# Two-layer transformer: biased multi-head attention, Sinkhorn routing, mixture of experts

A Trainium2 kernel in raw Bass, and a series of changes to it. Each change is traced through the code, then its result is given.

`Queues` records one instruction list per engine, and each instruction waits for semaphore counts of the earlier marks passed to it; `Ring` hands out buffer slots together with the marks of their last readers. In `attention` the loop runs over (head group, batch) pairs, eight key tiles and four heads. TensorE writes scores into one of three PSUM slots, VectorE adds the reversed bias row when there are tables, and ScalarE stores the exponential in a `probs` slot. One key tile later `queue_pv` multiplies those slots by `m.v` into the accumulator `O`; after the eighth tile `O` is copied to `o_sb`, and `finish` transposes and normalises it. Two versions of attention are built, one with a fixed shift and one with row maxima, and a flag computed from a score bound selects between them.

## The inputs

The reference program's inputs, by name, type and shape:

~~~text
L0_attn_x: float32 [4, 1024, 256]
L0_attn_wq_c: float32 [256]
L0_attn_wq_b: float32 [256]
L0_attn_wk_c: float32 [256]
L0_attn_wk_b: float32 [256]
L0_attn_wv_c: float32 [256]
L0_attn_wv_b: float32 [256]
L0_attn_wo_c: float32 [256]
L0_attn_wo_b: float32 [256]
L0_ffn_gate_W: float32 [8, 256]
L0_ffn_W_gate: float32 [8, 1024, 256]
L0_ffn_W_up: float32 [8, 1024, 256]
L0_ffn_W_down: float32 [8, 256, 1024]
L1_attn_w_in: float32 [256, 768]
L1_attn_w_gate: float32 [256, 512]
L1_attn_b_gate: float32 [512]
L1_attn_amplitudes: float32 [16, 21]
L1_attn_sharpness: float32 [16, 21]
L1_attn_offsets: float32 [16, 21]
L1_ffn_weight_fp8: float32 [256, 256]
L1_ffn_bias: float32 [256]
L1_ffn_input_scale: float32 [1]
L1_ffn_weight_scale: float32 [1]
~~~

## The kernel

This version passes the check below. Parts that the changes do not touch are left out, as marked.

~~~python
import numpy as np
from contextlib import ExitStack
import concourse.bass as bass
from concourse import mybir
FP32 = mybir.dt.float32
BF16 = mybir.dt.bfloat16
FP32R = mybir.dt.float32r
I32 = mybir.dt.int32
ALU = mybir.AluOpType
ACT = mybir.ActivationFunctionType
AX = mybir.AxisListType
P = 128
B, S, D = 4, 1024, 256
N = B * S
NT = N // P
BT = S // P
DC = D // P
H, HD = 16, 16
GH = 4
NG = H // GH
VW = HD + 1
EXPERTS, F = 8, 1024
FC = F // P
LN_EPS = 1e-5
SINKHORN_EPS, SINKHORN_ITERS = 0.05, 20
MOE_TILES = 2 * NT + EXPERTS - 1
SCORE_SCALE = HD ** -0.5
HALF = 512
Q_SLOTS = (0, 0, 0, 1, 1, 2)
K_SLOTS = (0, 1, 2, 0, 1, 0)
QK_ROWS = len(Q_SLOTS) * HD
MAX_PARTS = 3
FAST_RANGE = 60.0
TINY = 1.1754944e-38
class Done:
    def __init__(self, sem, step):
        self.sem, self.step, self.needed, self.value = sem, step, False, None
class Sem:
    def __init__(self, handle):
        self.handle, self.marks = handle, []
    def mark(self, step=1):
        done = Done(self, step)
        self.marks.append(done)
        return done
    def number(self):
        count = 0
        for done in self.marks:
            if done.needed or done.step > 1:
                count += done.step
                done.value = count
class Queues:
    ENGINES = ("tensor", "vector", "scalar", "gpsimd", "sync")
    def __init__(self, nc, ctx, name="main"):
        self.nc, self.ctx, self.name = nc, ctx, name
        self.steps = {e: [] for e in self.ENGINES}
        self.done = {e: Sem(ctx.enter_context(nc.semaphore(f"{name}_{e}_done"))) for e in self.ENGINES}
        self.lanes = {}
        self.branches = []
    def _queue(self, engine, emit, after, done):
        waits = []
        for a in after:
            if a is not None:
                a.needed = True
                waits.append(a)
        self.steps[engine].append((emit, waits, done))
        return done
    def pe(self, emit, *after):
        return self._queue("tensor", emit, after, self.done["tensor"].mark())
    def dve(self, emit, *after):
        return self._queue("vector", emit, after, self.done["vector"].mark())
    def act(self, emit, *after):
        return self._queue("scalar", emit, after, self.done["scalar"].mark())
    def pool(self, emit, *after):
        return self._queue("gpsimd", emit, after, self.done["gpsimd"].mark())
    def lane(self, name):
        if name not in self.lanes:
            self.lanes[name] = Sem(self.ctx.enter_context(self.nc.semaphore(f"{self.name}_{name}")))
        return self.lanes[name]
    def dma(self, lane, out, in_, *after, queue="sync"):
        done = self.lane(lane).mark(16)
        return self._queue(queue, lambda e: e.dma_start(out, in_), after, done)
    def dma_by(self, queue, lane, emit, *after):
        return self._queue(queue, emit, after, self.lane(lane).mark(16))
    def load_tables(self, name):
        self.steps["scalar"].append((lambda e: e.preload_act_table_set(name), [], None))
    def either(self, flag, if_set, if_clear):
        self.branches += [if_set, if_clear]
        for name in self.ENGINES:
            def emit(eng, name=name):
                is_set = eng.value_load(flag, min_val=0, max_val=1)
                with eng.If(is_set > 0):
                    if_set.play(eng, name)
                with eng.If(is_set < 1):
                    if_clear.play(eng, name)
            self.steps[name].append((emit, [], None))
    def barrier(self):
        arrived = [self._queue(e, lambda eng: eng.drain(), (), self.done[e].mark()) for e in self.ENGINES]
        arrived += [lane.marks[-1] for lane in self.lanes.values() if lane.marks]
        for e in self.ENGINES:
            self._queue(e, None, arrived, None)
    def number(self):
        for sem in [*self.done.values(), *self.lanes.values()]:
            sem.number()
        for branch in self.branches:
            branch.number()
    def play(self, eng, name):
        waited = {}
        for emit, waits, done in self.steps[name]:
            for w in waits:
                if waited.get(w.sem, 0) < w.value:
                    eng.wait_ge(w.sem.handle, w.value)
                    waited[w.sem] = w.value
            if emit is not None:
                instruction = emit(eng)
                if done is not None and (done.needed or done.step > 1):
                    instruction.then_inc(done.sem.handle, done.step)
    def emit(self):
        self.number()
        block = self.ctx.enter_context(self.nc.Block())
        block.tensor(lambda eng: self.play(eng, "tensor"))
        block.vector(lambda eng: self.play(eng, "vector"))
        block.scalar(lambda eng: self.play(eng, "scalar"))
        block.gpsimd(lambda eng: self.play(eng, "gpsimd"))
        block.sync(lambda eng: self.play(eng, "sync"))
LN_EXP = "natural_log_exp_and_others"
class Ring:
    def __init__(self, n):
        self.n, self.at, self.readers = n, 0, [()] * n
    def take(self):
        slot = self.at
        self.at = (slot + 1) % self.n
        return slot, self.readers[slot]
    def free(self, slot, *readers):
        self.readers[slot] = readers
class Arena:
    def __init__(self, nc):
        self.nc, self.stack = nc, ExitStack()
    def __call__(self, name, shape, dtype=FP32):
        return self.stack.enter_context(self.nc.sbuf_tensor(name, shape, dtype))
    def close(self):
        self.stack.close()
class Machine:
    pass
def make_constants(m):
    q, sb = m.q, m.keep
    m.ident = sb("ident", [P, P])
    m.ident16 = sb("ident16", [P, P], BF16)
    m.ones = sb("ones", [P, P])
    m.head_ones = sb("head_ones", [P, P // HD], BF16)
    m.ones16 = sb("ones16", [P, P // HD], BF16)
    m.before = sb("before", [P, P])
    z = q.pool(lambda e: e.memset(m.ident[:, :], 0.0))
    z16 = q.pool(lambda e: e.memset(m.ident16[:, :], 0.0))
    o = q.pool(lambda e: e.memset(m.ones[:, :], 1.0))
    o16 = q.pool(lambda e: e.memset(m.ones16[:, :], 1.0))
    i1 = q.pool(lambda e: e.affine_select(out=m.ident[:, :], in_=m.ident[:, :], compare_op=ALU.not_equal,
                                          fill=1.0, base=0, pattern=[[-1, P]], channel_multiplier=1), z)
    i2 = q.pool(lambda e: e.affine_select(out=m.ident16[:, :], in_=m.ident16[:, :],
# ... lines 159 to 168 left out
    m.constants = q.pool(lambda e: e.memset(m.ones16[:, :], 1.0), i1, i2, h2, b1)
def across(row, parts):
    return bass.AP(tensor=row.tensor, offset=row.offset, ap=[[0, parts], *[list(x) for x in row.ap]])
def layernorm(m, w, x, xn, *ready, factor=None):
    q = m.q
    stats, mv, v, y, t = w["stats"], w["mv"], w["v"], w["y"], w["t"]
    marks = [q.dve(lambda e, i=i: e.bn_stats(stats[:, i, :], x[:, i, :]), *ready) for i in range(BT)]
    marks = [q.dve(lambda e, i=i: e.bn_aggr(mv[:, i, :], stats[:, i, :]), marks[i]) for i in range(BT)]
    v1 = q.dve(lambda e: e.tensor_scalar(v[:, :], mv[:, :, 1], LN_EPS, None, ALU.add), marks[-1])
# ... lines 178 to 182 left out
    a = q.dve(lambda e: e.tensor_tensor(y[:, :], y[:, :], t[:, :], ALU.mult), a)
    if factor is not None:
        a = q.dve(lambda e: e.tensor_scalar(y[:, :], y[:, :], factor, None, ALU.mult), a)
    for i in range(BT):
        last = q.dve(lambda e, i=i: e.tensor_scalar(xn[:, i, :], x[:, i, :], mv[:, i, 0:1], y[:, i:i + 1],
                                                    ALU.subtract, ALU.mult), a)
    return last
def layernorm_scratch(sb, name):
    return {"stats": sb(name + "stats", [P, BT, 6]), "mv": sb(name + "mv", [P, BT, 2]),
            "v": sb(name + "v", [P, BT]), "y": sb(name + "y", [P, BT]), "t": sb(name + "t", [P, BT])}
def transpose_batch(m, ring, src, dst, ready, dst_free=()):
    q = m.q
    out = []
    for c in range(DC):
        slot, free = ring.take()
        ps = m.psum[:, slot * S:(slot + 1) * S]
        for t in range(BT):
            tr = q.pe(lambda e, t=t, c=c, ps=ps: e.transpose(ps[:, t * P:(t + 1) * P],
                                                             src[:, t, c * P:(c + 1) * P], m.ident[:, :]),
                      ready, m.constants, *free)
        cp = q.act(lambda e, c=c, ps=ps: e.activation(dst[:, c, :], ps, ACT.Copy), tr, *dst_free)
        ring.free(slot, cp)
        out.append(cp)
    return out
def project(m, layer, open_batch, weights, biases, parts):
    q, nc = m.q, m.nc
    sb = Arena(nc)
    n = f"L{layer}_"
    w = [sb(n + f"w{i}", [P, DC, D]) for i in range(3)]
    b_qk = sb(n + "b_qk", [P, 2, DC])
    b_v = sb(n + "b_v", [P, D])
    x = sb(n + "x", [P, 2, BT, D])
    xn = sb(n + "xn", [P, 2, BT, D])
    xT = sb(n + "xT", [P, 2, DC, S])
    split = [sb(n + f"part{i}", [P, 2, S], BF16) for i in range(3)]
    rest = sb(n + "rest", [P, 2, S])
    square = sb(n + "square", [P, 2, S], BF16)
    lnw = layernorm_scratch(sb, n)
    nmax = m.norms
    got_w = [q.dma(n + "w_in", w[i][:, :, :], weights[i].rearrange("(c p) n -> p c n", p=P), queue="scalar")
             for i in range(3)][-1]
    if biases is None:
        zb = q.dve(lambda e: e.memset(b_qk[:, :, :], 0.0))
        zv = q.dve(lambda e: e.memset(b_v[:, :], 0.0))
        bias_ready = (zb, zv)
    else:
        for i in range(2):
            last = q.dma(n + "b_in", b_qk[:, i, :], biases[i], queue="scalar")
        last = q.dma(n + "b_in", b_v[:, :], across(biases[2], P), queue="scalar")
        bias_ready = (last,)
    ones_in = q.pool(lambda e: e.memset(m.v[:, :, :], 1.0))
    ring = Ring(4)
    x_ring, xT_ring, part_ring, rest_ring, square_ring = Ring(2), Ring(2), Ring(2), Ring(2), Ring(2)
    def fetch(b):
        xs, free = x_ring.take()
        return xs, open_batch(b, xs, x[:, xs, :, :], free)
    def normalise(fetched):
        xs, combine = fetched
        got, kept = combine()
        return xs, kept, layernorm(m, lnw, x[:, xs, :, :], xn[:, xs, :, :], got)
    def turn(xs, kept, normed):
        ts, t_free = xT_ring.take()
        made = transpose_batch(m, ring, xn[:, xs, :, :], xT[:, ts, :, :], normed, t_free)
        x_ring.free(xs, *made, *kept)
        return ts, made
# ... lines 248 to 250 left out
    for b in range(B):
# ... lines 252 to 254 left out
        for op in range(2):
            for c in range(DC):
                slot, free = ring.take()
                ps = m.psum[:, slot * S:(slot + 1) * S]
                for j in range(S // HALF):
                    for k in range(DC):
                        mm = q.pe(lambda e, op=op, c=c, j=j, k=k, ps=ps, ts=ts: e.matmul(
                            ps[:, j * HALF:(j + 1) * HALF], w[op][:, k, c * P:(c + 1) * P],
                            xT[:, ts, k, j * HALF:(j + 1) * HALF], start=(k == 0), stop=(k == DC - 1)),
                            got_w, *made, *free)
                bias = b_qk[:, op, c:c + 1]
                s, s_free = part_ring.take()
                hi = q.act(lambda e, s=s, ps=ps, bias=bias: e.activation(split[0][:, s, :], ps, ACT.Identity,
                                                                         bias=bias), mm, *bias_ready, *s_free)
                z, z_free = square_ring.take()
                sq = q.act(lambda e, z=z, s=s: e.activation(square[:, z, :], split[0][:, s, :], ACT.Square),
                           hi, *z_free)
                r, r_free = rest_ring.take()
                rs = q.dve(lambda e, s=s, r=r, ps=ps, bias=bias: e.scalar_tensor_tensor(
                    out=rest[:, r, :], in0=ps, scalar=bias, in1=split[0][:, s, :], op0=ALU.add,
                    op1=ALU.subtract), hi, *r_free)
                ring.free(slot, rs)
                mid = q.act(lambda e, s=s, r=r: e.activation(split[1][:, s, :], rest[:, r, :], ACT.Copy), rs)
                low = q.pool(lambda e, s=s, r=r: e.tensor_tensor(split[2][:, s, :], rest[:, r, :],
                                                                 split[1][:, s, :], ALU.subtract), mid, *s_free)
                rest_ring.free(r, low)
                sent = [q.dma(n + f"part_out{s}", parts[op, i, b, c * P:(c + 1) * P, :], split[i][:, s, :], done)
                        for i, done in enumerate((hi, mid, low))][-1]
                part_ring.free(s, sent, sq)
                def norms(op=op, c=c, b=b, z=z, sq=sq):
                    nslot, n_free = ring.take()
                    nps = m.psum[0:P // HD, nslot * S:(nslot + 1) * S]
                    for j in range(S // HALF):
                        nm = q.pe(lambda e, j=j: e.matmul(
                            nps[:, j * HALF:(j + 1) * HALF], m.head_ones[:, :],
                            square[:, z, j * HALF:(j + 1) * HALF], start=True, stop=True), sq, *n_free)
                    square_ring.free(z, nm)
                    mx = q.dve(lambda e: e.reduce_max(nmax[:, op, c * B + b:c * B + b + 1], nps, AX.X), nm)
                    ring.free(nslot, mx)
                if waiting:
                    waiting.pop(0)()
                waiting.append(norms)
        if b + 1 < B:
            ahead = turn(*normal)
        if b + 2 < B:
            fetched = fetch(b + 2)
        for half in range(2):
            slot, free = ring.take()
            ps = m.psum[:, slot * S:(slot + 1) * S]
            for i in range(BT // 2):
                t = half * (BT // 2) + i
                for k in range(DC):
                    mm = q.pe(lambda e, i=i, t=t, k=k, ps=ps, ts=ts: e.matmul(
                        ps[:, i * D:(i + 1) * D], xT[:, ts, k, t * P:(t + 1) * P], w[2][:, k, :],
                        start=(k == 0), stop=(k == DC - 1)), *free)
# ... lines 310 to 321 left out
def load_tokens(m, x_dram):
    src = x_dram.rearrange("(b t p) d -> b p t d", p=P, t=BT)
    def open_batch(b, slot, x, free):
        got = m.q.dma(f"x_in{slot}", x, src[b, :, :, :], *free)
        return lambda: (got, ())
    return open_batch
def score_bound(m, layer, table_range):
# ... lines 329 to 331 left out
    a = q.dve(lambda e: e.reduce_max(s[0:H // DC, 8:9], s[0:H // DC, 0:DC * B], AX.X), a)
    t = q.pe(lambda e: e.transpose(m.psum[0:1, 0:H // DC], s[0:H // DC, 8:9],
                                   m.ident[0:H // DC, 0:H // DC]), a)
    a = q.dve(lambda e: e.reduce_max(s[0:1, 9:10], m.psum[0:1, 0:H // DC], AX.X), t)
    a = q.dve(lambda e: e.tensor_scalar(s[0:1, 9:10], s[0:1, 9:10], 1e-12, 1e15, ALU.max, ALU.min), a)
    a = q.act(lambda e: e.activation(s[0:1, 9:10], s[0:1, 9:10], ACT.Ln), a)
    a = q.act(lambda e: e.activation(s[0:1, 10:11], s[0:1, 9:10], ACT.Exp, scale=0.5), a)
    a = q.dve(lambda e: e.tensor_scalar(s[0:1, 10:11], s[0:1, 10:11], 1.01 * SCORE_SCALE, None, ALU.mult), a)
    if table_range is not None:
        hi = q.dve(lambda e: e.tensor_tensor(s[0:1, 11:12], s[0:1, 10:11], table_range[:, 0:1], ALU.add), a)
        lo = q.dve(lambda e: e.tensor_tensor(s[0:1, 12:13], s[0:1, 10:11], table_range[:, 1:2], ALU.add), a)
    else:
        hi = q.dve(lambda e: e.tensor_copy(s[0:1, 11:12], s[0:1, 10:11]), a)
        lo = q.dve(lambda e: e.tensor_copy(s[0:1, 12:13], s[0:1, 10:11]), a)
    a = q.dve(lambda e: e.tensor_tensor(s[0:1, 13:14], s[0:1, 11:12], s[0:1, 12:13], ALU.add), hi, lo)
    flag = q.dve(lambda e: e.tensor_scalar(m.flag[0:1, 0:1], s[0:1, 13:14], FAST_RANGE, None, ALU.is_le), a)
    b = q.pe(lambda e: e.matmul(m.psum[:, HALF:HALF + 1], m.ones[0:1, :], s[0:1, 11:12], start=True, stop=True), a)
    c = q.dve(lambda e: e.tensor_scalar(m.shift[:, 0:1], m.psum[:, HALF:HALF + 1], -1.0, None, ALU.mult), b)
    return flag, c
def attention(m, layer, parts, tables, om, order, row_max):
    q, nc = m.q, m.nc
    sb = Arena(nc)
    n = f"A{layer}{'r' if row_max else 'f'}_"
    rows = QK_ROWS + MAX_PARTS if row_max else QK_ROWS
    qa = sb(n + "qa", [P, 2, GH, S], BF16)
    ka = sb(n + "ka", [P, 2, GH, S], BF16)
    n_probs = 8
    probs = sb(n + "probs", [P, n_probs, S])
    o_sb = sb(n + "o_sb", [P, 2, S])
    rec = sb(n + "rec", [P, 2, BT, GH])
    TW = 2 * S - P
    if tables is not None:
        bias = sb(n + "bias", [P, 1 if row_max else 2, GH, TW])
        if row_max:
            mirrored = sb(n + "mirrored", [P, 1, GH, TW])
    s_ring, p_ring, qk_ring, o_ring, t_ring = Ring(3), Ring(n_probs), Ring(2), Ring(2), Ring(1 if row_max else 2)
    O = m.psum[:, 3 * S:4 * S]
    o_free = ()
    src = parts.rearrange("o i b (h d) t -> o i b d h t", d=HD)
    q.load_tables(LN_EXP)
    if row_max:
        nm = sb(n + "nm", [P, GH * BT])
        rm = sb(n + "rm", [GH * BT, P])
        rmp = sb(n + "rmp", [GH * BT, MAX_PARTS, P], BF16)
        one = q.pool(lambda e: e.memset(ka[QK_ROWS:P, :, :, :], 1.0))
    def load(g, b):
        s, free = qk_ring.take()
        for op, slots, dst in ((0, Q_SLOTS, qa), (1, K_SLOTS, ka)):
            for r, part in enumerate(slots):
                got = q.dma(n + f"qk_in{s}", dst[r * HD:(r + 1) * HD, s, :, :],
                            src[op, part, b, :, g * GH:(g + 1) * GH, :], *free)
        return s, got
    def load_table(g):
        s, free = t_ring.take()
        for i in range(GH):
            for which, dst in enumerate((bias, mirrored) if row_max else (bias,)):
                row = tables[which, g * GH + i, :]
                got = q.dma(n + f"bias_in{s}", dst[:, s, i, :],
                            bass.AP(tensor=row.tensor, offset=row.offset, ap=[[1, P], [1, TW]]), *free)
        return s, got
    todo = []
    def finish(g, b, os_, moved):
        slot, free = s_ring.take()
        ps = m.psum[:, slot * S:(slot + 1) * S]
        for t in range(BT):
            tr = q.pe(lambda e, t=t, os_=os_, ps=ps: e.transpose(
                ps[:, t * P:(t + 1) * P], o_sb[:, os_, t * P:(t + 1) * P], m.ident[:, :]), moved, *free)
        v = ps.rearrange("p (t i c) -> p t i c", i=GH, c=P // GH)
        rc = q.dve(lambda e, v=v, os_=os_: e.reciprocal(rec[:, os_, :, :], v[:, :, :, HD]), tr)
        r = rec[:, os_, :, :]
        r = bass.AP(tensor=r.tensor, offset=r.offset, ap=[*[list(a) for a in r.ap], [0, HD]])
        nr = q.dve(lambda e, v=v, r=r, g=g, b=b: e.tensor_tensor(
            om[:, b * BT:(b + 1) * BT, g * GH * HD:(g + 1) * GH * HD].rearrange("p t (i d) -> p t i d", d=HD),
            v[:, :, :, 0:HD], r, ALU.mult), rc)
        s_ring.free(slot, nr)
        o_ring.free(os_, nr)
    def find_row_max(b, s, got, t_slot, t_got):
        for i in range(GH):
            for t in range(BT):
                slot, free = s_ring.take()
                ps = m.psum[:, slot * S:(slot + 1) * S]
                for j in range(S // HALF):
                    mm = q.pe(lambda e, i=i, t=t, j=j, ps=ps: e.matmul(
                        ps[:, j * HALF:(j + 1) * HALF], qa[0:QK_ROWS, s, i, t * P:(t + 1) * P],
                        ka[0:QK_ROWS, s, i, j * HALF:(j + 1) * HALF], start=True, stop=True), got, *free)
                if tables is not None:
                    row = mirrored[:, t_slot, i, P * t:P * t + S][:, ::-1]
                    mm = q.dve(lambda e, ps=ps, row=row: e.scalar_tensor_tensor(
                        out=ps, in0=ps, scalar=SCORE_SCALE, in1=row, op0=ALU.mult, op1=ALU.add), mm, t_got)
                mx = q.dve(lambda e, i=i, t=t, ps=ps: e.tensor_reduce(
                    out=nm[:, i * BT + t:i * BT + t + 1], in_=ps, axis=AX.X, op=ALU.max, negate=True), mm)
                s_ring.free(slot, mx)
        if tables is not None:
            mx = q.dve(lambda e: e.tensor_scalar(nm[:, :], nm[:, :], 1.0 / SCORE_SCALE, None, ALU.mult), mx)
        slot, free = s_ring.take()
        ps = m.psum[:, slot * S:(slot + 1) * S]
        tr = q.pe(lambda e: e.transpose(ps[0:GH * BT, 0:P], nm[:, :], m.ident[:, :]), mx, *free)
        a = q.dve(lambda e: e.tensor_copy(rmp[:, 0, :], ps[0:GH * BT, 0:P]), tr)
        a = q.dve(lambda e: e.tensor_tensor(rm[:, :], ps[0:GH * BT, 0:P], rmp[:, 0, :], ALU.subtract), a)
        s_ring.free(slot, a)
        a = q.dve(lambda e: e.tensor_copy(rmp[:, 1, :], rm[:, :]), a)
        a = q.dve(lambda e: e.tensor_tensor(rmp[:, 2, :], rm[:, :], rmp[:, 1, :], ALU.subtract), a)
        for i in range(MAX_PARTS):
            row = QK_ROWS + i
            got = q.dma(n + "max_in", qa[row:row + 1, s, :, :].rearrange("a h t -> a (h t)"),
                        rmp[:, i, :], a)
        q.dve(lambda e: e.memset(rm[:, 0:1], 0.0), got)
        return got
    groups = list(order)
    loads = {0: load(*groups[0])}
    table_of, tables_at = {}, {}
    if tables is not None:
        table_of[groups[0][0]] = load_table(groups[0][0])
    quads = []
    state = {}
    def queue_pv(j):
        nonlocal o_free
        g, b, kt, slots, exps = quads[0]
        for i in range(GH):
            h = g * GH + i
            pv = q.pe(lambda e, i=i, j=j, h=h, kt=kt, b=b, sl=slots[i]: e.matmul(
                O[32 * i:32 * (i + 1), j * HALF:(j + 1) * HALF],
                m.v[:, b * BT + kt, h * VW:h * VW + 32], probs[:, sl, j * HALF:(j + 1) * HALF],
                start=(kt == 0), stop=(kt == BT - 1)), *exps, *(o_free if kt == 0 else ()))
        if j == 0:
            return
        quads.pop(0)
        for sl in slots:
            p_ring.free(sl, pv)
        if kt == BT - 1:
            os_, free = o_ring.take()
            if tables is None:
                moved = q.dve(lambda e, os_=os_: e.tensor_copy(o_sb[:, os_, :], O), pv, *free)
            else:
                moved = q.act(lambda e, os_=os_: e.activation(o_sb[:, os_, :], O, ACT.Copy), pv, *free)
            o_free = (moved,)
            todo.append([g, b, os_, moved])
    def drain():
        while quads:
            for j in range(S // HALF):
                queue_pv(j)
        while todo:
            finish(*todo.pop(0))
    for at, (g, b) in enumerate(groups):
        s, got = loads.pop(at)
        ready = (got,)
        t_slot = None
        if tables is not None:
            if g not in table_of:
                table_of[g] = load_table(g)
            t_slot, t_got = table_of[g]
        if row_max:
            drain()
            ready = (got, find_row_max(b, s, got, t_slot, t_got if tables is not None else None), one)
        for kt in range(BT):
            slots, exps = [], []
            for i in range(GH):
                slot, free = s_ring.take()
                ps = m.psum[:, slot * S:(slot + 1) * S]
                for j in range(S // HALF):
                    mm = q.pe(lambda e, i=i, j=j, kt=kt, s=s, ps=ps: e.matmul(
                        ps[:, j * HALF:(j + 1) * HALF], ka[0:rows, s, i, kt * P:(kt + 1) * P],
                        qa[0:rows, s, i, j * HALF:(j + 1) * HALF], start=True, stop=True), *ready, *free)
                sl, p_free = p_ring.take()
                shift = {} if row_max else {"bias": m.shift[:, 0:1]}
                if tables is None:
                    ex = q.act(lambda e, sl=sl, ps=ps, shift=shift: e.activation(
                        probs[:, sl, :], ps, ACT.Exp, scale=SCORE_SCALE, **shift), mm, *p_free)
                    s_ring.free(slot, ex)
                else:
                    row = bias[:, t_slot, i, P * kt:P * kt + S][:, ::-1]
                    biased = q.dve(lambda e, sl=sl, ps=ps, row=row: e.scalar_tensor_tensor(
                        out=probs[:, sl, :], in0=ps, scalar=SCORE_SCALE, in1=row, op0=ALU.mult, op1=ALU.add),
                        mm, t_got, *p_free)
                    s_ring.free(slot, biased)
                    ex = q.act(lambda e, sl=sl, shift=shift: e.activation(
                        probs[:, sl, :], probs[:, sl, :], ACT.Exp, **shift), biased)
                slots.append(sl)
                exps.append(ex)
                if i >= 2 and quads:
                    queue_pv(i - 2)
                if i == 3 and kt == 2 and todo:
                    finish(*todo.pop(0))
            quads.append((g, b, kt, slots, exps))
            if kt == 0 and at + 1 < len(groups):
                loads[at + 1] = load(*groups[at + 1])
                g1 = groups[at + 1][0]
                if tables is not None and not row_max and g1 not in table_of:
                    table_of[g1] = load_table(g1)
        qk_ring.free(s, mm)
        if tables is not None and not any(x[0] == g for x in groups[at + 1:]):
            t_ring.free(t_slot, biased)
    drain()
    q.barrier()
    sb.close()
def widen(ap, n):
    return bass.AP(tensor=ap.tensor, offset=ap.offset, ap=[*[list(a) for a in ap.ap], [0, n]])
def repeat(ap, n):
    a = [list(x) for x in ap.ap]
    return bass.AP(tensor=ap.tensor, offset=ap.offset, ap=[a[0], [0, n], *a[1:]])
def close_first_attention(m, om, x_dram, wo_dram, bo_dram, gate_dram, x1_dram, rows_dram, la):
    q = m.q
    sb = Arena(m.nc)
    wo = sb("wo", [P, DC, D])
    bo = sb("bo", [P, D])
    gate = sb("gate", [P, DC, EXPERTS])
    x = sb("c_x", [P, 3, BT, D])
    x1 = sb("c_x1", [P, 3, BT, D])
    omT = sb("c_omT", [P, 2, DC, S])
    xn1 = sb("c_xn1", [P, NT, D])
    xnT = sb("c_xnT", [P, 2, DC, S])
    lnw = layernorm_scratch(sb, "c_")
    q.dma("close_w", wo[:, :, :], wo_dram.rearrange("(c p) n -> p c n", p=P))
    q.dma("close_w", bo[:, :], across(bo_dram, P))
    got_w = q.dma("close_w", gate[:, :, :], gate_dram.rearrange("(c p) n -> p c n", p=P))
    ring = Ring(4)
    x_ring, x1_ring, omT_ring, xnT_ring = Ring(3), Ring(3), Ring(2), Ring(2)
    x_src = x_dram.rearrange("(b t p) d -> b p t d", p=P, t=BT)
    x1_dst = x1_dram.rearrange("(b t p) d -> b p t d", p=P, t=BT)
    def open_batch(b):
        s, free = x_ring.take()
        got = q.dma(f"c_x_in{s}", x[:, s, :, :], x_src[b, :, :, :], *free)
        biased = q.pool(lambda e, s=s: e.tensor_tensor(x[:, s, :, :], x[:, s, :, :], repeat(bo[:, :], BT),
                                                       ALU.add), got, got_w)
        o, o_free = omT_ring.take()
        r, r_free = x1_ring.take()
        made = transpose_batch(m, ring, om[:, b * BT:(b + 1) * BT, :], omT[:, o, :, :], None, o_free)
        for half in range(2):
            slot, free = ring.take()
            ps = m.psum[:, slot * S:(slot + 1) * S]
            for i in range(BT // 2):
                t = half * (BT // 2) + i
                for k in range(DC):
                    mm = q.pe(lambda e, i=i, t=t, k=k, ps=ps, o=o: e.matmul(
                        ps[:, i * D:(i + 1) * D], omT[:, o, k, t * P:(t + 1) * P], wo[:, k, :],
                        start=(k == 0), stop=(k == DC - 1)), *made, got_w, *free)
            t0 = half * (BT // 2)
            added = q.dve(lambda e, s=s, r=r, half=half, t0=t0, ps=ps: e.tensor_tensor(
                x1[:, r, t0:t0 + BT // 2, :], ps.rearrange("p (t d) -> p t d", d=D),
                x[:, s, half * (BT // 2):(half + 1) * (BT // 2), :], ALU.add), mm, biased, *r_free)
            ring.free(slot, added)
        omT_ring.free(o, mm)
        x_ring.free(s, added)
        normed = layernorm(m, lnw, x1[:, r, :, :], xn1[:, b * BT:(b + 1) * BT, :], added)
        x1_ring.free(r, normed, q.dma(f"x1_out{r}", x1_dst[b, :, :, :], x1[:, r, :, :], added))
        q.dma("rows_out", rows_dram.rearrange("(p t) d -> p t d", p=P)[:, b * BT:(b + 1) * BT, :],
              xn1[:, b * BT:(b + 1) * BT, :], normed)
        return normed
    def route_batch(b, normed):
# ... lines 581 to 584 left out
        for t in range(BT):
            for k in range(DC):
                mm = q.pe(lambda e, t=t, k=k, ps=ps, o=o: e.matmul(
                    ps[:, t * EXPERTS:(t + 1) * EXPERTS], xnT[:, o, k, t * P:(t + 1) * P], gate[:, k, :],
                    start=(k == 0), stop=(k == DC - 1)), *made, *free)
# ... lines 590 to 595 left out
    for b in range(B):
        if b + 2 < B:
            opened.append(open_batch(b + 2))
        route_batch(b, opened[b])
    q.barrier()
    sb.close()
def sinkhorn(m, la, pi, beside):
# ... lines 603 to 605 left out
    E = EXPERTS
# ... lines 607 to 619 left out
    for _ in range(SINKHORN_ITERS):
        next(beside, None)
        a = q.dve(lambda e: e.reduce_max(mx[:, :], la[:, :, :], AX.X), a)
        a = q.dve(lambda e: e.tensor_tensor(la[:, :, :], la[:, :, :], widen(mx[:, :], E), ALU.subtract), a)
        a = q.act(lambda e: e.activation(ex[:, :, :], la[:, :, :], ACT.Exp), a)
        a = q.dve(lambda e: e.reduce_sum(sm[:, :], ex[:, :, :], AX.X), a)
        a = q.act(lambda e: e.activation(sm[:, :], sm[:, :], ACT.Ln), a)
        a = q.dve(lambda e: e.tensor_tensor(la[:, :, :], la[:, :, :], widen(sm[:, :], E), ALU.subtract), a)
        a = q.dve(lambda e: e.reduce_max(cm[:, :], by_expert, AX.X), a)
        a = q.pe(lambda e: e.transpose(ps_t, cm[:, :], m.ident[:, :]), a)
        a = q.dve(lambda e: e.reduce_max(gm[:, :], ps_t, AX.X), a)
        a = q.dve(lambda e: e.tensor_scalar(dg[:, :], m.ident[0:E, 0:E], gm[:, 0:1], None, ALU.mult), a)
# ... lines 632 to 643 left out
W_BUFS = 2
AHEAD = W_BUFS + 1
def route(m, pi, slots, tokens, plan):
    q = m.q
    sb = Arena(m.nc)
    E = EXPERTS
# ... lines 650 to 670 left out
    J = MOE_TILES
# ... lines 672 to 756 left out
    T = m.psum[:, 2 * HALF:2 * HALF + MOE_TILES]
# ... lines 758 to 795 left out
EXPERT, SECOND, THIRD, FOURTH, IS_NEW, BUFFER, OTHER_BUFFER = range(7)
ROW_BUFS = 6
def experts(m, tokens, plan, weights, rows_dram, queue_y):
    q = m.q
    sb = Arena(m.nc)
    WIDE = 2 * DC * F + FC * D
    DOWN_AT = 2 * DC * F
# ... lines 803 to 811 left out
    J = MOE_TILES
    GU = m.psum[:, 0:2 * F].rearrange("p (a f) -> p a f", a=2)
    HT = m.psum[:, 2 * F:3 * F]
    XT = m.psum[:, 3 * F:3 * F + DC * P]
    Y = m.psum[:, 3 * F + HALF:3 * F + HALF + D]
    x_ring, xT_ring, y_ring = Ring(ROW_BUFS), Ring(2), Ring(2)
    buffer_of = {}
    def planned(eng, row, j):
        return eng.value_load(plan[0:1, row, j:j + 1], min_val=0, max_val=(1 if row == IS_NEW else
                                                                           W_BUFS - 1 if row >= BUFFER else
                                                                           EXPERTS - 1))
    def fetch_first(row, buf, a, b, lane, *after):
        return q.dma_by("sync", lane, lambda e: e.dma_start(
            w_raw[:, buf, a:b], weights[bass.ds(planned(e, row, 0), 1), :, a:b].rearrange("e p n -> p (e n)")),
            *after)
    def fetch(j, cond, after):
        def emit(e):
            only_if = {"cond": planned(e, IS_NEW, j) > 0} if cond else {}
            return e.dma_start(w_raw[:, bass.ds(planned(e, OTHER_BUFFER, j), 1), :],
                               weights[bass.ds(planned(e, FOURTH, j), 1), :, :].rearrange("e p n -> p e n"),
                               **only_if)
        return q.dma_by("sync", "weights_in", emit, after)
    def high_part(j, a, b, got, *free, flag=None, is_set=1):
        got.needed = True
        def emit(e):
            buf = bass.ds(planned(e, OTHER_BUFFER, j), 1)
            is_new = planned(e, IS_NEW, j if flag is None else flag)
            with e.If(is_new > 0 if is_set else is_new < 1):
                e.wait_ge(got.sem.handle, got.value)
                e.activation(w_high[:, buf, a:b].bitcast(FP32R), w_raw[:, buf, a:b], ACT.Copy)
            return e.drain()
        return q.act(emit, *free)
    def low_part(j, high, flag=None, is_set=1):
        def emit(e):
            buf = bass.ds(planned(e, OTHER_BUFFER, j), 1)
            is_new = planned(e, IS_NEW, j if flag is None else flag)
            with e.If(is_new > 0 if is_set else is_new < 1):
                e.tensor_tensor(w_low[:, buf, :].bitcast(FP32R), w_raw[:, buf, :], w_high[:, buf, :], ALU.subtract)
            return e.drain()
        return q.pool(emit, high)
    def load_rows(j):
        s, free = x_ring.take()
        return s, q.dma_by("gpsimd", f"rows_in{s}", lambda e: e.indirect_dma_start(
            out=x[:, s, :], out_offset=None, in_=rows_dram,
            in_offset=bass.IndirectOffsetOnAxis(ap=tokens[:, j:j + 1], axis=0)), *free)
# ... lines 857 to 869 left out
    def buffer(e, j):
        if j not in buffer_of:
            buffer_of[j] = planned(e, BUFFER, j)
        return buffer_of[j]
    def wait_for_weights(j):
        usual = None if j == 1 else split_done["second"] if j == 2 else split_done[j - 2]
        late = split_done[j - 1]
        def emit(e):
            with e.If(buffer(e, j) != buffer(e, j - 1)):
                if usual is not None:
                    e.wait_ge(usual.sem.handle, usual.value)
                    with e.If(buffer(e, j - 1) != buffer(e, j - 2)):
                        e.wait_ge(late.sem.handle, late.value)
                else:
                    e.wait_ge(late.sem.handle, late.value)
# ... lines 885 to 887 left out
        q.steps["tensor"].append((emit, [], None))
    def product(j, out, left, at, n, start, stop, ready, free):
        for i, (part, w) in enumerate(((0, w_high), (0, w_low), (1, w_high))):
            def emit(e, part=part, w=w, i=i):
                moving = w[:, bass.ds(buffer(e, j), 1), at:at + n].rearrange("p a n -> p (a n)")
                return e.matmul(out, left[part].bitcast(FP32R), moving.bitcast(FP32R),
                                start=start and i == 0, stop=stop and i == 2)
            mm = q.pe(emit, *ready, *free)
        return mm
    def up_product(j, which, o, ready, free):
        for half in range(F // HALF):
            for c in range(DC):
                mm = product(j, GU[:, which, half * HALF:(half + 1) * HALF],
                             (xT[:, o, 0, c, :], xT[:, o, 1, c, :]), (which * DC + c) * F + half * HALF, HALF,
                             c == 0, c == DC - 1, ready, free)
        return mm
    def turn_hidden(done):
        nonlocal HT_free, hid_free
        for f in range(FC):
            tr = q.pe(lambda e, f=f: e.transpose(HT[:, f * P:(f + 1) * P], hid[:, f * P:(f + 1) * P],
                                                 m.ident[:, :]), done, *HT_free)
        hid_free = (tr,)
        high, low = (hT[:, i, :, :].rearrange("p f n -> p (f n)") for i in range(2))
        h = q.act(lambda e: e.activation(high.bitcast(FP32R), HT, ACT.Copy), tr, *hT_free)
        l = q.dve(lambda e: e.tensor_tensor(low.bitcast(FP32R), HT, high, ALU.subtract), h)
        HT_free = (l,)
        return l
    def down(j, ready):
        nonlocal Y_free, hT_free
        for f in range(FC):
            mm = product(j, Y, (hT[:, 0, f, :], hT[:, 1, f, :]), DOWN_AT + f * D, D, f == 0, f == FC - 1, ready, Y_free)
        hT_free = (mm,)
        o, free = y_ring.take()
        cp = q.act(lambda e: e.activation(y[:, o, :], Y, ACT.Copy), mm, *free)
        Y_free = (cp,)
        y_ring.free(o, q.dma(f"y_out{o}", queue_y[j * P:(j + 1) * P, :], y[:, o, :], cp, queue="scalar"))
        return mm
# ... lines 925 to 989 left out
    def combine(b, slot, x, got, gathered):
        for k in range(2):
            r, here = gathered[k]
            for i in range(BT):
                t = b * BT + i
                done = q.dve(lambda e, k=k, r=r, i=i, t=t, x=x: e.scalar_tensor_tensor(
                    out=x[:, i, :], in0=rows[k][:, r, i, :], scalar=pi[:, t, k:k + 1], in1=x[:, i, :],
                    op0=ALU.mult, op1=ALU.add), here, got)
            rings[k].free(r, done)
            got = done
        return done, (q.dma(f"x2_out{slot}", x2_dst[b, :, :, :], x, done),)
    return open_batch
def bias_tables(m, sb, amplitudes, sharpness, offsets, tables_dram, table_range):
# ... lines 1003 to 1005 left out
    R = H * terms // groups
    W = 2 * S
# ... lines 1008 to 1042 left out
    L = W - 1
# ... lines 1044 to 1081 left out
    def fetch(b):
        s, free = x_ring.take()
        return s, q.dma(f"x2_in{s}", x[:, s, :, :], x2_src[b, :, :, :], *free)
# ... lines 1085 to 1162 left out
def build_program(nc, ctx, t, out_dram):
# ... lines 1164 to 1166 left out
    m.psum = ctx.enter_context(nc.psum_tensor("psum", [P, 8 * HALF], FP32))[:, :]
    def scratch(name, shape, dtype=FP32):
        return nc.dram_tensor(name, shape, dtype, kind="Internal").ap()
# ... lines 1170 to 1181 left out
    slots = m.keep("slots", [P, 2, NT], I32)
    def attend(layer, om, tables, order):
        main = m.q
        paths = []
        for row_max in (False, True):
            m.q = Queues(nc, ctx, f"a{layer}{'rowmax' if row_max else 'shift'}")
            attention(m, layer, parts, tables, om, order, row_max)
            paths.append(m.q)
        m.q = main
        main.either(m.flag[0:1, 0:1], *paths)
        main.barrier()
        main.load_tables(LN_EXP)
# ... lines 1194 to 1226 left out
def kernel(**inputs):
# ... lines 1228 to 1232 left out
    def circulant(c):
        n = np.arange(D)
        return c[(n[None, :] - n[:, None]) % D]
    def by_chunk(v):
        return v.reshape(-1, P).T
    def by_rows(v):
        return v.reshape(3, -1).T
    def expert_rows(wg, wu, wd):
        up = [w.transpose(0, 2, 1).reshape(EXPERTS, DC, P, F).transpose(0, 2, 1, 3).reshape(EXPERTS, P, -1)
              for w in (wg, wu)]
        down = wd.transpose(0, 2, 1).reshape(EXPERTS, FC, P, D).transpose(0, 2, 1, 3).reshape(EXPERTS, P, -1)
        return np.concatenate([*up, down], axis=2)
# ... lines 1245 to 1261 left out
    for name, value in laid.items():
        value = np.ascontiguousarray(value)
        arrays[f"in_{name}"] = value
        tensors[name] = nc.dram_tensor(f"in_{name}", value.shape, mybir.dt.from_np(value.dtype),
                                       kind="ExternalInput").ap()
    out = nc.dram_tensor("out_x", [N, D], FP32, kind="ExternalOutput").ap()
# ... lines 1268 to 1272 left out
~~~

## The check

Each version is built for the chip and then run in the instruction-level simulator with its race detector on. The run must end, and the outputs must be finite and agree with the reference within bounds. A version can fail by a data race (a PSUM bank conflict among them), a semaphore race, a deadlock, NaN or inf, wrong values, a read of memory that it has not written, or a refusal by the build. The simulator fills memory that was never written with NaN and refuses most reads of bytes that still belong to an earlier tile.

## Change 1, to the kernel above

~~~diff
--- before.py
+++ after.py
@@ -204,6 +204,8 @@
         ring.free(slot, cp)
         out.append(cp)
     return out
+PE_BIASED = (5, 6, 7)
+PARTS_FROM = P * PE_BIASED[0]
 def project(m, layer, open_batch, weights, biases, parts):
     q, nc = m.q, m.nc
     sb = Arena(nc)
@@ -355,16 +357,20 @@
     rows = QK_ROWS + MAX_PARTS if row_max else QK_ROWS
     qa = sb(n + "qa", [P, 2, GH, S], BF16)
     ka = sb(n + "ka", [P, 2, GH, S], BF16)
-    n_probs = 8
+    n_probs, n_out = (8, 2) if tables is None or row_max else (7, 1)
     probs = sb(n + "probs", [P, n_probs, S])
-    o_sb = sb(n + "o_sb", [P, 2, S])
-    rec = sb(n + "rec", [P, 2, BT, GH])
+    o_sb = sb(n + "o_sb", [P, n_out, S])
+    rec = sb(n + "rec", [P, n_out, BT, GH])
     TW = 2 * S - P
     if tables is not None:
         bias = sb(n + "bias", [P, 1 if row_max else 2, GH, TW])
         if row_max:
             mirrored = sb(n + "mirrored", [P, 1, GH, TW])
-    s_ring, p_ring, qk_ring, o_ring, t_ring = Ring(3), Ring(n_probs), Ring(2), Ring(2), Ring(1 if row_max else 2)
+        else:
+            bias_parts = sb(n + "bias_parts", [P, 2, TW - PARTS_FROM])
+            ident_r = sb(n + "ident_r", [P, P])
+            ident_ready = q.dve(lambda e: e.tensor_copy(ident_r[:, :].bitcast(FP32R), m.ident[:, :]))
+    s_ring, p_ring, qk_ring, o_ring, t_ring = Ring(3), Ring(n_probs), Ring(2), Ring(n_out), Ring(1 if row_max else 2)
     O = m.psum[:, 3 * S:4 * S]
     o_free = ()
     src = parts.rearrange("o i b (h d) t -> o i b d h t", d=HD)
@@ -389,6 +395,14 @@
                 got = q.dma(n + f"bias_in{s}", dst[:, s, i, :],
                             bass.AP(tensor=row.tensor, offset=row.offset, ap=[[1, P], [1, TW]]), *free)
         return s, got
+    def split_bias(t_slot, got, free):
+        b0 = bias[:, t_slot, 0, PARTS_FROM:TW]
+        h = q.dve(lambda e: e.tensor_scalar(bias_parts[:, 0, :].bitcast(FP32R), b0, 1.0 / SCORE_SCALE, None,
+                                            ALU.mult), got, *free)
+        return q.dve(lambda e: e.scalar_tensor_tensor(
+            out=bias_parts[:, 1, :].bitcast(FP32R), in0=b0, scalar=1.0 / SCORE_SCALE, in1=bias_parts[:, 0, :],
+            op0=ALU.mult, op1=ALU.subtract), h)
+    parts_of, parts_free = None, ()
     todo = []
     def finish(g, b, os_, moved):
         slot, free = s_ring.take()
@@ -480,6 +494,8 @@
             if g not in table_of:
                 table_of[g] = load_table(g)
             t_slot, t_got = table_of[g]
+            if not row_max and parts_of != g:
+                parts_of, parts_got = g, split_bias(t_slot, t_got, parts_free)
         if row_max:
             drain()
             ready = (got, find_row_max(b, s, got, t_slot, t_got if tables is not None else None), one)
@@ -488,13 +504,24 @@
             for i in range(GH):
                 slot, free = s_ring.take()
                 ps = m.psum[:, slot * S:(slot + 1) * S]
+                by_pe = tables is not None and not row_max and i == 0 and kt in PE_BIASED
                 for j in range(S // HALF):
-                    mm = q.pe(lambda e, i=i, j=j, kt=kt, s=s, ps=ps: e.matmul(
+                    mm = q.pe(lambda e, i=i, j=j, kt=kt, s=s, ps=ps, by_pe=by_pe: e.matmul(
                         ps[:, j * HALF:(j + 1) * HALF], ka[0:rows, s, i, kt * P:(kt + 1) * P],
-                        qa[0:rows, s, i, j * HALF:(j + 1) * HALF], start=True, stop=True), *ready, *free)
+                        qa[0:rows, s, i, j * HALF:(j + 1) * HALF], start=True, stop=not by_pe), *ready, *free)
+                    for part in range(2 if by_pe else 0):
+                        to = P * kt + S - j * HALF - PARTS_FROM
+                        mm = q.pe(lambda e, j=j, ps=ps, part=part, to=to: e.matmul(
+                            ps[:, j * HALF:(j + 1) * HALF], ident_r[:, :].bitcast(FP32R),
+                            bias_parts[:, part, to - HALF:to][:, ::-1].bitcast(FP32R), start=False,
+                            stop=(part == 1)), parts_got, ident_ready)
+                if by_pe:
+                    parts_free = (mm,)
+                if i >= 2 and quads:
+                    queue_pv(i - 2)
                 sl, p_free = p_ring.take()
                 shift = {} if row_max else {"bias": m.shift[:, 0:1]}
-                if tables is None:
+                if tables is None or by_pe:
                     ex = q.act(lambda e, sl=sl, ps=ps, shift=shift: e.activation(
                         probs[:, sl, :], ps, ACT.Exp, scale=SCORE_SCALE, **shift), mm, *p_free)
                     s_ring.free(slot, ex)
@@ -508,8 +535,6 @@
                         probs[:, sl, :], probs[:, sl, :], ACT.Exp, **shift), biased)
                 slots.append(sl)
                 exps.append(ex)
-                if i >= 2 and quads:
-                    queue_pv(i - 2)
                 if i == 3 and kt == 2 and todo:
                     finish(*todo.pop(0))
             quads.append((g, b, kt, slots, exps))
~~~

The change adds part of one head's bias on the tensor engine, using identity matmuls over `bias_parts`, reduces `n_probs` and `n_out` on the table path, and calls `queue_pv` before `p_ring.take`. Two things are to be checked: whether every reused `probs` slot has its PV readers recorded by `p_ring.free` before it is taken, and whether the `bias_parts` matmuls add the same reversed bias columns into `ps`.

On the table path with `row_max` false, `n_probs` is 7 and a key tile takes four slots. Tile 0 takes 0 to 3, and tile 1 takes 4, 5 and 6 for heads 0 to 2. At head 3 the moved line first runs `queue_pv(1)`, which calls `p_ring.free(sl, pv)` on 0 to 3; then `p_ring.take` returns slot 0 with that `pv`. Every slot returns seven takes later: head 0's to head 3 of the next tile, the others to the tile after. Both follow the free. Matmuls complete in program order, as the Trainium skill's TensorE page states, so the last `pv` covers the quad.

In the VectorE form, column c of half j receives bias column P\*kt + S - 1 - 512j - c. `bias_parts` begins at column 640, and its reversed slice ending at `to` selects the same column. `to` runs from 512 to 1280, the buffer's width. Up to rounding, the two parts sum to bias / `SCORE_SCALE`, which `scale=SCORE_SCALE` undoes, and `start=False` makes both parts add to the scores. The next `split_bias` waits for `parts_free`, the last of these matmuls. The single `o_sb` slot is taken at kt 0 of the following group and freed by `finish` at kt 2, before the next take one group later.

Verdict: it passes the check.

Result: the version passed the check.

## Change 2, on top of change 1

~~~diff
--- before.py
+++ after.py
@@ -357,20 +357,22 @@
     rows = QK_ROWS + MAX_PARTS if row_max else QK_ROWS
     qa = sb(n + "qa", [P, 2, GH, S], BF16)
     ka = sb(n + "ka", [P, 2, GH, S], BF16)
-    n_probs, n_out = (8, 2) if tables is None or row_max else (7, 1)
+    n_probs, n_out = (8, 2) if tables is None or row_max else (8, 1)
     probs = sb(n + "probs", [P, n_probs, S])
     o_sb = sb(n + "o_sb", [P, n_out, S])
     rec = sb(n + "rec", [P, n_out, BT, GH])
     TW = 2 * S - P
     if tables is not None:
-        bias = sb(n + "bias", [P, 1 if row_max else 2, GH, TW])
+        n_tables = GH if row_max else 2 * GH - 1
+        bias = sb(n + "bias", [P, n_tables, TW])
+        t_ring = Ring(n_tables)
         if row_max:
-            mirrored = sb(n + "mirrored", [P, 1, GH, TW])
+            mirrored = sb(n + "mirrored", [P, n_tables, TW])
         else:
             bias_parts = sb(n + "bias_parts", [P, 2, TW - PARTS_FROM])
             ident_r = sb(n + "ident_r", [P, P])
             ident_ready = q.dve(lambda e: e.tensor_copy(ident_r[:, :].bitcast(FP32R), m.ident[:, :]))
-    s_ring, p_ring, qk_ring, o_ring, t_ring = Ring(3), Ring(n_probs), Ring(2), Ring(n_out), Ring(1 if row_max else 2)
+    s_ring, p_ring, qk_ring, o_ring = Ring(3), Ring(n_probs), Ring(2), Ring(n_out)
     O = m.psum[:, 3 * S:4 * S]
     o_free = ()
     src = parts.rearrange("o i b (h d) t -> o i b d h t", d=HD)
@@ -387,16 +389,15 @@
                 got = q.dma(n + f"qk_in{s}", dst[r * HD:(r + 1) * HD, s, :, :],
                             src[op, part, b, :, g * GH:(g + 1) * GH, :], *free)
         return s, got
-    def load_table(g):
-        s, free = t_ring.take()
-        for i in range(GH):
-            for which, dst in enumerate((bias, mirrored) if row_max else (bias,)):
-                row = tables[which, g * GH + i, :]
-                got = q.dma(n + f"bias_in{s}", dst[:, s, i, :],
-                            bass.AP(tensor=row.tensor, offset=row.offset, ap=[[1, P], [1, TW]]), *free)
-        return s, got
+    def load_table(g, i):
+        slot, free = t_ring.take()
+        for which, dst in enumerate((bias, mirrored) if row_max else (bias,)):
+            row = tables[which, g * GH + i, :]
+            got = q.dma(n + f"bias_in{slot}", dst[:, slot, :],
+                        bass.AP(tensor=row.tensor, offset=row.offset, ap=[[1, P], [1, TW]]), *free)
+        return slot, got
     def split_bias(t_slot, got, free):
-        b0 = bias[:, t_slot, 0, PARTS_FROM:TW]
+        b0 = bias[:, t_slot, PARTS_FROM:TW]
         h = q.dve(lambda e: e.tensor_scalar(bias_parts[:, 0, :].bitcast(FP32R), b0, 1.0 / SCORE_SCALE, None,
                                             ALU.mult), got, *free)
         return q.dve(lambda e: e.scalar_tensor_tensor(
@@ -419,7 +420,7 @@
             v[:, :, :, 0:HD], r, ALU.mult), rc)
         s_ring.free(slot, nr)
         o_ring.free(os_, nr)
-    def find_row_max(b, s, got, t_slot, t_got):
+    def find_row_max(b, s, got, table):
         for i in range(GH):
             for t in range(BT):
                 slot, free = s_ring.take()
@@ -429,7 +430,8 @@
                         ps[:, j * HALF:(j + 1) * HALF], qa[0:QK_ROWS, s, i, t * P:(t + 1) * P],
                         ka[0:QK_ROWS, s, i, j * HALF:(j + 1) * HALF], start=True, stop=True), got, *free)
                 if tables is not None:
-                    row = mirrored[:, t_slot, i, P * t:P * t + S][:, ::-1]
+                    t_slot, t_got = table[i]
+                    row = mirrored[:, t_slot, P * t:P * t + S][:, ::-1]
                     mm = q.dve(lambda e, ps=ps, row=row: e.scalar_tensor_tensor(
                         out=ps, in0=ps, scalar=SCORE_SCALE, in1=row, op0=ALU.mult, op1=ALU.add), mm, t_got)
                 mx = q.dve(lambda e, i=i, t=t, ps=ps: e.tensor_reduce(
@@ -453,9 +455,9 @@
         return got
     groups = list(order)
     loads = {0: load(*groups[0])}
-    table_of, tables_at = {}, {}
+    table_of = {}
     if tables is not None:
-        table_of[groups[0][0]] = load_table(groups[0][0])
+        table_of[groups[0][0]] = [load_table(groups[0][0], i) for i in range(GH)]
     quads = []
     state = {}
     def queue_pv(j):
@@ -489,16 +491,17 @@
     for at, (g, b) in enumerate(groups):
         s, got = loads.pop(at)
         ready = (got,)
-        t_slot = None
+        table = None
         if tables is not None:
-            if g not in table_of:
-                table_of[g] = load_table(g)
-            t_slot, t_got = table_of[g]
+            table = table_of.setdefault(g, [])
+            while len(table) < GH:
+                table.append(load_table(g, len(table)))
             if not row_max and parts_of != g:
-                parts_of, parts_got = g, split_bias(t_slot, t_got, parts_free)
+                parts_of, parts_got = g, split_bias(*table[0], parts_free)
+        last_of_table = not any(x[0] == g for x in groups[at + 1:])
         if row_max:
             drain()
-            ready = (got, find_row_max(b, s, got, t_slot, t_got if tables is not None else None), one)
+            ready = (got, find_row_max(b, s, got, table), one)
         for kt in range(BT):
             slots, exps = [], []
             for i in range(GH):
@@ -526,11 +529,14 @@
                         probs[:, sl, :], ps, ACT.Exp, scale=SCORE_SCALE, **shift), mm, *p_free)
                     s_ring.free(slot, ex)
                 else:
-                    row = bias[:, t_slot, i, P * kt:P * kt + S][:, ::-1]
+                    t_slot, t_got = table[i]
+                    row = bias[:, t_slot, P * kt:P * kt + S][:, ::-1]
                     biased = q.dve(lambda e, sl=sl, ps=ps, row=row: e.scalar_tensor_tensor(
                         out=probs[:, sl, :], in0=ps, scalar=SCORE_SCALE, in1=row, op0=ALU.mult, op1=ALU.add),
                         mm, t_got, *p_free)
                     s_ring.free(slot, biased)
+                    if last_of_table:
+                        t_ring.free(t_slot, biased)
                     ex = q.act(lambda e, sl=sl, shift=shift: e.activation(
                         probs[:, sl, :], probs[:, sl, :], ACT.Exp, **shift), biased)
                 slots.append(sl)
@@ -542,10 +548,8 @@
                 loads[at + 1] = load(*groups[at + 1])
                 g1 = groups[at + 1][0]
                 if tables is not None and not row_max and g1 not in table_of:
-                    table_of[g1] = load_table(g1)
+                    table_of[g1] = [load_table(g1, i) for i in range(GH - 1)]
         qk_ring.free(s, mm)
-        if tables is not None and not any(x[0] == g for x in groups[at + 1:]):
-            t_ring.free(t_slot, biased)
     drain()
     q.barrier()
     sb.close()
~~~

The change gives each head's table its own `bias` slot, prefetches three of the next group's four tables, and calls `t_ring.free` per head during a table's last group. Two things are to be checked: whether the last `biased` recorded for a slot follows every read of it, including those in `split_bias` and `find_row_max`, and whether each reused slot is freed before `load_table` takes it.

In a table's last group every `biased` replaces its slot's reader. Heads 1 to 3 end with kt 7. With `row_max` false, head 0 ends with kt 4, because kt 5 to 7 take the `by_pe` branch, whose matmuls read `bias_parts`. `split_bias` reads `bias`, and `find_row_max` reads `mirrored`, in VectorE instructions queued before that group's tile loop. Each of these reads has a later waiter, so it is `needed` and increments the same VectorE semaphore. The final `biased` count therefore includes all of them.

`attend` gives both paths the same `order`. In the version it starts from, the row-max path had one table slot and never reloaded a table, which is right only if a table's groups are consecutive. With seven slots, a slot returns seven takes later. Head 0's slot goes to head 3 of the next table, loaded once the old table's last group is queued. The slots of heads 1 to 3 go to the prefetch of the table after that. With `row_max` there are four slots, and each head's slot is taken again at the next table's first group. Every take follows its free.

Verdict: it passes the check.

Result: the version passed the check.

## Change 3, on top of change 1

~~~diff
--- before.py
+++ after.py
@@ -504,24 +504,13 @@
             for i in range(GH):
                 slot, free = s_ring.take()
                 ps = m.psum[:, slot * S:(slot + 1) * S]
-                by_pe = tables is not None and not row_max and i == 0 and kt in PE_BIASED
                 for j in range(S // HALF):
-                    mm = q.pe(lambda e, i=i, j=j, kt=kt, s=s, ps=ps, by_pe=by_pe: e.matmul(
+                    mm = q.pe(lambda e, i=i, j=j, kt=kt, s=s, ps=ps: e.matmul(
                         ps[:, j * HALF:(j + 1) * HALF], ka[0:rows, s, i, kt * P:(kt + 1) * P],
-                        qa[0:rows, s, i, j * HALF:(j + 1) * HALF], start=True, stop=not by_pe), *ready, *free)
-                    for part in range(2 if by_pe else 0):
-                        to = P * kt + S - j * HALF - PARTS_FROM
-                        mm = q.pe(lambda e, j=j, ps=ps, part=part, to=to: e.matmul(
-                            ps[:, j * HALF:(j + 1) * HALF], ident_r[:, :].bitcast(FP32R),
-                            bias_parts[:, part, to - HALF:to][:, ::-1].bitcast(FP32R), start=False,
-                            stop=(part == 1)), parts_got, ident_ready)
-                if by_pe:
-                    parts_free = (mm,)
-                if i >= 2 and quads:
-                    queue_pv(i - 2)
+                        qa[0:rows, s, i, j * HALF:(j + 1) * HALF], start=True, stop=True), *ready, *free)
                 sl, p_free = p_ring.take()
                 shift = {} if row_max else {"bias": m.shift[:, 0:1]}
-                if tables is None or by_pe:
+                if tables is None:
                     ex = q.act(lambda e, sl=sl, ps=ps, shift=shift: e.activation(
                         probs[:, sl, :], ps, ACT.Exp, scale=SCORE_SCALE, **shift), mm, *p_free)
                     s_ring.free(slot, ex)
@@ -535,6 +524,8 @@
                         probs[:, sl, :], probs[:, sl, :], ACT.Exp, **shift), biased)
                 slots.append(sl)
                 exps.append(ex)
+                if i >= 2 and quads:
+                    queue_pv(i - 2)
                 if i == 3 and kt == 2 and todo:
                     finish(*todo.pop(0))
             quads.append((g, b, kt, slots, exps))
~~~

The change removes the tensor-engine bias path from the head loop and moves `queue_pv` back after the exponential, keeping the reduced `n_probs` and `n_out`. Two things are to be checked: whether `p_ring.free` has recorded a `probs` slot's PV readers before `p_ring.take` returns that slot, and whether the single `o_sb` slot is read by `finish` before `queue_pv` takes it again.

With tables and `row_max` false, `n_probs` is still 7. In the first group tile 0 takes slots 0 to 3, and tile 1 takes 4, 5 and 6 for heads 0 to 2. After head 2's exponential `queue_pv(0)` queues the first-half PV matmuls and frees nothing. Head 3 then queues its scores and calls `p_ring.take`, which returns slot 0 with readers `()`. Only after head 3's `exps.append(ex)` does `queue_pv(1)` queue the second-half PV reads of slots 0 to 3 and call `p_ring.free(sl, pv)`.

Head 3's `scalar_tensor_tensor` writes slot 0 after waiting for its own score `mm`, `t_got` and an empty `p_free`. On TensorE that `mm` stands before the second-half matmul that reads tile 0's slot 0. VectorE's write and TensorE's read therefore both become ready behind the same `mm`, with no wait between them: a race.

The single `o_sb` slot does hold. It is taken at kt 0 of the following group, `finish` frees it with `nr` at kt 2, and the next take comes one group later.

Verdict: it fails with a data race.

Result: the version failed with a data race.

~~~text
RaceCondition: Single-core race (core 0)
WRITE(A1f_probs) without proper synchronization with prior op READ(A1f_probs) which is PE instruction #7163, but this WRITE is only synchronized with PE instructions through #7162.
Prior Instruction I-23322 :  PE Matmult out=[dt.float32@psum_set+3584:[[4096, 32], [1, 512]]] in=[dt.float32@A1f_probs_set+512:[[7168, 128], [1, 512]], dt.float32@v1_set:[[9216, 128], [1, 32]]] start_tensor_calc=True stop_tensor_calc=False tile_size=(128, 32) tile_position=(0, 0) 
[cut]
~~~
